# A change to a kernel

A Trainium2 kernel in Tile for eight cores. Each change is traced through the code before it is run; then its result is given, and at the end why.

## The inputs

From the reference program:

~~~python
kernel_name = 'mk_seq_preln_d1_jaxref_r4_45ac32'
~~~

The reference program's inputs, by name, type and shape, before any split over the cores:

~~~text
L0_attn_x: bfloat16 [2, 2048, 256]
L0_attn_W_B: bfloat16 [16, 256]
L0_attn_W_C: bfloat16 [16, 256]
L0_attn_W_dt1: bfloat16 [64, 256]
L0_attn_W_dt2: bfloat16 [256, 64]
L0_attn_b_dt2: bfloat16 [256]
L0_attn_log_A: bfloat16 [256, 16]
L0_attn_D_skip: bfloat16 [256]
L0_ffn_Wr: bfloat16 [256, 8]
L0_ffn_br: bfloat16 [8]
L0_ffn_W1: bfloat16 [8, 256, 1024]
L0_ffn_b1: bfloat16 [8, 1024]
L0_ffn_W2: bfloat16 [8, 1024, 256]
L0_ffn_b2: bfloat16 [8, 256]
~~~

## The kernel

This version passes the check below.

~~~python
from contextlib import ExitStack
import concourse.bass as bass
import concourse.tile as tile
from concourse import mybir
from concourse.libnrt import PhysicalAddress, get_dma_mask_from_physical, logical_to_physical_core_id
A = mybir.ActivationFunctionType
OP = mybir.AluOpType
AX = mybir.AxisListType
F32 = mybir.dt.float32
F16 = mybir.dt.float16
BF = mybir.dt.bfloat16
PSUM = bass.MemoryType.PSUM
GROUP = [list(range(8))]
A2A = "R P S F -> S P R F"
T, D, N, R, E, H = 2048, 256, 16, 64, 8, 1024
NB = 4
TB = T // NB
KB = TB // 128
CAP = 128
QUARTER = ("core_b", "hbm")
def input_shard_spec():
    return {
        "L0_attn_x": ("core_a", None, None),
        "L0_attn_W_dt2": (QUARTER, None),
        "L0_attn_b_dt2": (QUARTER,),
        "L0_attn_log_A": (QUARTER, None),
        "L0_attn_D_skip": (QUARTER,),
    }
def bc(ap, axis, n):
    v = ap.unsqueeze(axis)
    return v.broadcast_to([n if i == axis else d for i, d in enumerate(v.shape)])
def kernel(tc, ins, outs):
    nc = tc.nc
    out = outs[0]
    x = ins["L0_attn_x"]
    V, S, G, PE = nc.vector, nc.scalar, nc.gpsimd, nc.tensor
    with (
        tc.manual_schedule(),
        tc.tile_pool(name="const", bufs=1) as cp,
        tc.tile_pool(name="wts", bufs=1) as wp,
        tc.tile_pool(name="keep", bufs=1) as kp,
        tc.tile_pool(name="ptp", bufs=1, space=PSUM) as ptp,
        tc.tile_pool(name="pdw", bufs=2, space=PSUM) as pdw,
    ):
        xt = [kp.tile([128, KB, D], BF, name=f"xt{j}") for j in range(NB)]
        xo = [kp.tile([128, KB, 64], BF, name=f"xo{j}") for j in range(NB)]
        wst = cp.tile([32, D], BF, name="wst")
        wdt1 = cp.tile([64, D], BF, name="wdt1")
        wd2 = cp.tile([64, R], BF, name="wd2")
        la = cp.tile([128, N], BF, name="la")
        lat = cp.tile([8, 128], BF, name="lat")
        wd2T = cp.tile([64, 128], BF, name="wd2T")
        bdt = cp.tile([128, 1], BF, name="bdt")
        dsk = cp.tile([64, 1], BF, name="dsk")
        logA = ins["L0_attn_log_A"]
        S.preload_act_table_set("natural_log_exp_and_others")
        xsrc = x[0, :, :].rearrange("(j k p) d -> j p k d", j=NB, p=128)
        nc.sync.dma_start(out=xt[0][:, 0:2], in_=xsrc[0][:, 0:2])
        nc.sync.dma_start(out=xt[0][:, 2:4], in_=xsrc[0][:, 2:4])
        nc.scalar.dma_start(out=la[0:64, :], in_=logA[:, :])
        nc.gpsimd.dma_start(out=la[64:128, :], in_=logA[:, :])
        nc.scalar.dma_start(out=wdt1[:], in_=ins["L0_attn_W_dt1"][:, :])
        nc.scalar.dma_start(out=wst[0:16, :], in_=ins["L0_attn_W_B"][:, :])
        nc.scalar.dma_start(out=wst[16:32, :], in_=ins["L0_attn_W_C"][:, :])
        nc.gpsimd.dma_start(out=wd2[:], in_=ins["L0_attn_W_dt2"][:, :])
        pid = nc.sync.partition_id()
        dq = pid % 4
        def load_xo(j):
            src = x[0, j * TB:(j + 1) * TB, bass.ds(dq * 64, 64)].rearrange("(k p) d -> p k d", p=128)
            nc.sync.dma_start(out=xo[j][:], in_=src)
        load_xo(0)
        xq = kp.tile([128, NB - 1, D], BF, name="xq")
        xqs = x[0, TB:, :].rearrange("(j k p) d -> k p j d", j=NB - 1, p=128)
        nc.sync.dma_start(out=xq[:], in_=xqs[bass.ds(dq, 1)].rearrange("o p j d -> (o p) j d"))
        nc.sync.dma_start(out=xt[1][:], in_=xsrc[1])
        nc.sync.dma_start(out=lat[:], in_=logA[:, :].flatten().rearrange("(i p) -> i p", p=128))
        for h in range(2):
            nc.sync.dma_start(out=bdt[64 * h:64 * h + 64], in_=ins["L0_attn_b_dt2"][:].unsqueeze(1))
        nc.sync.dma_start(out=dsk[:], in_=ins["L0_attn_D_skip"][:].unsqueeze(1))
        load_xo(1)
        zz = cp.tile([128, 512], F16, name="zz")
        V.memset(zz[:], 0.0)
        vp = V.partition_id()
        ones = cp.tile([128, 128], F32, name="ones")
        idf = cp.tile([128, 128], F32, name="idf")
        G.memset(ones[:], 1.0)
        G.affine_select(out=idf[:], in_=ones[:], compare_op=OP.is_equal, fill=0.0, base=0,
                        pattern=[[-1, 128]], channel_multiplier=1)
        idb = cp.tile([128, 128], BF, name="idb")
        idh = cp.tile([128, 128], F16, name="idh")
        nidh = cp.tile([128, 128], F16, name="nidh")
        id2 = cp.tile([128, 64], F32, name="id2")
        G.tensor_copy(idb[:], idf[:])
        G.tensor_copy(idh[:], idf[:])
        G.tensor_tensor(id2[:], idf[:, 0:64], idf[:, 64:128], OP.add)
        eps = cp.tile([128, 1], F32, name="eps")
        V.memset(eps[:], 1e-5)
        wbr = cp.tile([128, 2, 128], BF, name="wbr")
        wcr = cp.tile([128, 2, 128], BF, name="wcr")
        wdt = cp.tile([128, 2, 128], F16, name="wdt")
        selA = cp.tile([128, 64, N], F16, name="selA")
        ysel = cp.tile([128, 8, 128], F16, name="ysel")
        ninv = cp.tile([128, 128], F16, name="ninv")
        w_all = [kp.tile([128, 2 + 2 * TB], F16, name=f"w_all{i}") for i in range(8)]
        for i in range(8):
            G.memset(w_all[i][:, 0:2], 0.0)
        stq = kp.tile([128, NB - 1, 6], F32, name="stq")
        mvq = kp.tile([128, NB - 1, 2], F32, name="mvq")
        rnq = kp.tile([128, NB - 1, 2], F32, name="rnq")
        rna = kp.tile([128, 8, NB - 1, 2], F32, name="rna")
        rnb = kp.tile([128, KB, NB - 1, 2], F32, name="rnb")
        xd = [kp.tile([128, TB], F16, name=f"xd{j}") for j in range(2)]
        x1 = kp.tile([128, NB, D], F32, name="x1")
        xn2 = kp.tile([128, NB, D], F16, name="xn2")
        oh = kp.tile([128, NB, E], F16, name="oh")
        dest = kp.tile([128, NB], F32, name="dest")
        perm = [[kp.tile([128, 4 * CAP], F16, name=f"perm{j}{s}") for s in range(2)] for j in range(NB)]
        xs = [kp.tile([128, 2, 2 * CAP], BF, name=f"xs{s}") for s in range(4)]
        most8 = kp.tile([128, E], F32, name="most8")
        cmx = kp.tile([128, 16], F32, name="cmx")
        wr = cp.tile([64, 4, E], BF, name="wr")
        nws = cp.tile([128, E], F32, name="nws")
        brb = cp.tile([128, E], BF, name="brb")
        iota8 = cp.tile([128, E], mybir.dt.uint32, name="iota8")
        capE = cp.tile([128, E], F32, name="capE")
        iotaE = cp.tile([128, E], F16, name="iotaE")
        iot = cp.tile([128, E * CAP], F16, name="iot")
        pad = cp.tile([128, 512], F16, name="pad")
        selo = cp.tile([128, 2, 64], F16, name="selo")
        iop = cp.tile([128, E], F32, name="iop")
        tri = cp.tile([128, 128], F16, name="tri")
        onh = cp.tile([128, 128], F16, name="onh")
        onb = cp.tile([64, 128], BF, name="onb")
        w1 = wp.tile([128, E, 2, H], BF, name="w1")
        w2 = wp.tile([128, E, 8, D], BF, name="w2")
        b1p = wp.tile([8, H], BF, name="b1p")
        b1T = wp.tile([128, 8, E], F32, name="b1T")
        b2b = wp.tile([128, E, D], BF, name="b2b")
        def load_experts(parts, gate):
            for u in parts:
                e = u // 2
                w, src = ((w2, "L0_ffn_W2") if u % 2 else (w1, "L0_ffn_W1"))
                if gate:
                    G.memset(w[0:1, e, 0, 0:1], 0.0)
                nc.sync.dma_start(out=w[:, e], in_=ins[src][e].rearrange("(k p) h -> p k h", p=128))
        with (
            tc.tile_pool(name="wk", bufs=2) as wk,
            tc.tile_pool(name="hot", bufs=4) as hot,
        ):
            wm = {}
            def warm(n, tag=None):
                if tag not in wm:
                    wm[tag] = (ptp.tile([128, 512], F32, name="pwm", tag=tag) if tag else
                               pdw.tile([128, 512], F32, name="pwm", tag="pw"))
                for _ in range(n):
                    PE.matmul(wm[tag][:], zz[:, 0:128], zz[:], start=True, stop=True)
            def late_consts():
                io = dict(channel_multiplier=0, base=0, allow_small_or_imprecise_dtypes=True)
                G.iota(iota8[:], pattern=[[1, E]], **io)
                G.iota(capE[:], pattern=[[CAP, E]], base=CAP, channel_multiplier=0, allow_small_or_imprecise_dtypes=True)
                G.iota(iotaE[:], pattern=[[1, E]], **io)
                G.memset(onh[:], 1.0)
                G.memset(onb[:], 1.0)
                G.affine_select(out=tri[:], in_=onh[:], compare_op=OP.is_gt, fill=0.0, base=0,
                                pattern=[[1, 128]], channel_multiplier=-1)
                G.iota(iot[:], pattern=[[1, E * CAP]], **io)
                G.iota(iop[:], pattern=[[CAP, E]], base=0, channel_multiplier=1, allow_small_or_imprecise_dtypes=True)
            def own_channels():
                for k in range(2):
                    V.tensor_copy(selo[:, k], pad[:, bass.ds((vp % 4) * 64 + (192 - 128 * k), 64)])
            def late_consts2():
                lc = ptp.tile([128, 512], F32, name="lc", tag="rt")
                pb1 = lc[:, 0:32].bitcast(BF).rearrange("p (a e) -> p a e", e=E)
                for hb in range(8):
                    PE.transpose(pb1[:, hb], b1p[:, hb * 128:(hb + 1) * 128], idb[0:8, 0:8])
                pws = lc[:, 64:64 + E]
                for q in range(4):
                    PE.matmul(pws, onb[:], wr[:, q], start=q == 0, stop=q == 3)
                S.copy(b1T[:], pb1)
                S.activation(nws[:], pws, A.Copy, scale=-1.0)
            def wprep1():
                p2 = ptp.tile([64, 64], BF, name="pw2", tag="py")
                PE.transpose(p2[:], wd2[:], idb[0:64, 0:64])
                S.copy(wd2T[:].rearrange("p (a r) -> p a r", a=2), bc(p2[:], 1, 2))
            def wprep1a():
                pwc = ptp.tile([128, 2, 128], F32, name="pwc", tag="pj")
                for k in range(2):
                    PE.matmul(pwc[:, k], wdt1[:, k * 128:(k + 1) * 128], wd2T[:], start=True, stop=True)
                S.copy(wdt[:], pwc[:])
                p = pdw.tile([128, 2, 32], BF, name="pw", tag="pa")
                for k in range(2):
                    PE.transpose(p[:, k, :], wst[:, k * 128:(k + 1) * 128], idb[0:32, 0:32])
                wtp["p"] = p
            def wprep1b():
                p = wtp["p"]
                S.copy(wbr[:].rearrange("p k (r n) -> p k r n", n=N), bc(p[:, :, 0:16], 2, 8))
            def wprep1c():
                S.copy(wcr[:].rearrange("p k (r n) -> p k r n", n=N), bc(wtp["p"][:, :, 16:32], 2, 8))
            wtp = {}
            Aq = cp.tile([128, N], F32, name="Aq")
            nA = cp.tile([128, N], F32, name="nA")
            inv = cp.tile([64, N], F32, name="inv")
            Ap = cp.tile([128, 8], F32, name="Ap")
            d8 = cp.tile([128, 8], F32, name="d8")
            def wprep2():
                S.activation(Aq[:], la[:], A.Exp)
                G.tensor_scalar(nA[:], Aq[:], -1.0, None, OP.mult)
                G.tensor_tensor(selA[:], bc(id2[:], 2, N), bc(nA[:], 1, 64), OP.mult)
                G.tensor_scalar(nidh[:], idf[:], -1.0, None, OP.mult)
            def wprep3():
                V.tensor_scalar(inv[:], Aq[0:64], -1.0, 1e-8, OP.mult, OP.add)
                V.tensor_reduce(d8[:], idf[:].rearrange("p (a n) -> p a n", n=N), AX.X, OP.add)
                V.tensor_scalar(Ap[:], Ap[:], -1.0, 1e-8, OP.mult, OP.add)
                V.reciprocal(inv[:], inv[:])
                V.reciprocal(Ap[:], Ap[:])
                V.tensor_scalar(inv[:], inv[:], -1.0, None, OP.mult)
                for i in range(8):
                    G.tensor_scalar(ysel[:, i, 8 * i:8 * i + 8], d8[:], Ap[:, i:i + 1], None, OP.mult)
            def wprep3a():
                p = pdw.tile([128, 8], BF, name="pw4", tag="pa")
                PE.transpose(p[:], lat[:], idb[0:8, 0:8])
                S.activation(Ap[:], p[:], A.Exp)
            def wprep4():
                p = ptp.tile([16, 64], F32, name="pw3", tag="rt")
                PE.transpose(p[:], inv[:], idf[0:64, 0:64])
                S.copy(ninv[0:16, 0:64], p[:])
            blk = [dict() for _ in range(NB)]
            stx = tc.collective(replica_groups=GROUP, shared_outs=[rna[:]], sems=1)
            stc = stx.__enter__()
            def p0(j, ks):
                B = blk[j]
                if ks[0] == 0:
                    B["st"] = wk.tile([128, KB, 6], F32, name="st")
                    B["mv"] = wk.tile([128, KB, 2], F32, name="mv")
                for k in ks:
                    V.bn_stats(B["st"][:, k], xt[j][:, k])
                for k in ks:
                    V.bn_aggr(B["mv"][:, k], B["st"][:, k])
            def rsqrt(o, v):
                S.activation(o, v, A.Ln, bias=eps[:])
                S.activation(o, o, A.Exp, scale=-0.5)
            def p1(j, ks=range(KB)):
                B = blk[j]
                if ks[0] == 0:
                    B["rs"] = wk.tile([128, KB], F32, name="rs")
                    B["nm"] = wk.tile([128, KB], F32, name="nm")
                c = slice(ks[0], ks[-1] + 1)
                rsqrt(B["rs"][:, c], B["mv"][:, c, 1])
            def p1b(j, ks=range(KB)):
                B = blk[j]
                c = slice(ks[0], ks[-1] + 1)
                V.scalar_tensor_tensor(B["nm"][:, c], B["mv"][:, c, 0], -1.0, B["rs"][:, c], OP.mult, OP.mult)
            def stat1():
                for k in range(NB - 1):
                    V.bn_stats(stq[:, k], xq[:, k])
            def stat1b():
                for k in range(NB - 1):
                    V.bn_aggr(mvq[:, k], stq[:, k])
            def stat2():
                rsqrt(rnq[:, :, 0], mvq[:, :, 1])
            def stat3():
                V.scalar_tensor_tensor(rnq[:, :, 1], mvq[:, :, 0], -1.0, rnq[:, :, 0], OP.mult, OP.mult)
                inc = stc.remote_dma_broadcast_einops(rna[:].rearrange("p r j s -> p r (j s)"),
                                                      rnq[:].rearrange("p j s -> p (j s)"),
                                                      remote_sem=stc.sems[0], repeat="R p f -> S p R f")
                stc.wait_inc(stc.sems[0], inc, acquire=[rna[:]])
                stx.__exit__(None, None, None)
            def stat4():
                V.tensor_copy(rnb[:], rna[:].rearrange("p (b q) j s -> p b q j s", b=2)[:, bass.ds(vp // 4, 1)]
                              .rearrange("p o q j s -> p (o q) j s"))
                for j in range(1, NB):
                    blk[j]["rs"] = rnb[:, :, j - 1, 0]
                    blk[j]["nm"] = rnb[:, :, j - 1, 1]
            def p2(j, ks=range(KB)):
                B = blk[j]
                if ks[0] == 0:
                    B["xn"] = wk.tile([128, KB, D], F16, name="xn")
                for k in ks:
                    xnorm(j, k, V if j == 2 or j == 1 and k < 1 else S)
            def xnorm(j, k, eng):
                B = blk[j]
                rs, nm = B["rs"][:, k:k + 1], B["nm"][:, k:k + 1]
                if eng is S:
                    S.activation(B["xn"][:, k], xt[j][:, k], A.Identity, bias=nm, scale=rs)
                else:
                    eng.tensor_scalar(B["xn"][:, k], xt[j][:, k], rs, nm, OP.mult, OP.add)
            def xonorm(j, k, eng):
                B = blk[j]
                rs, nm = B["rs"][:, k:k + 1], B["nm"][:, k:k + 1]
                if eng is S:
                    S.activation(B["xon"][:, k], xo[j][:, k], A.Identity, bias=nm, scale=rs)
                else:
                    eng.tensor_scalar(B["xon"][:, k], xo[j][:, k], rs, nm, OP.mult, OP.add)
            def xo_turn(j, copy):
                B = blk[j]
                if j:
                    po = ptp.tile([64, TB], F32, name="po", tag="rt" if j == 1 else "pj")
                    for k in range(2):
                        PE.matmul(po[:], selo[:, k], B["xnT"][k][:], start=k == 0, stop=k == 1)
                else:
                    po = ptp.tile([64, TB], F16, name="po", tag="pj")
                    for k in range(KB):
                        PE.transpose(po[:, k * 128:(k + 1) * 128], B["xon"][:, k], idh[:])
                B["xoT"] = wk.tile([64, TB], F16, name="xoT")
                copy(B["xoT"][:], po[:])
                B["xrep"] = wk.tile([128, 8, TB], F16, name="xrep")
                for i in range(8):
                    nc.sync.dma_start(out=B["xrep"][:, i], in_=bc(B["xoT"][8 * i:8 * i + 8, :], 1, 16))
            def p3(j):
                B = blk[j]
                B["xnT"] = [wk.tile([128, TB], F16, name=f"xnT{h}") for h in range(2)]
                if j:
                    pt = ptp.tile([128, 2, TB], F16, name="pt", tag="tp")
                    pts = [pt[:, 0], pt[:, 1]]
                else:
                    pts = [ptp.tile([128, TB], F16, name=f"pt{h}", tag=t)[:] for h, t in enumerate(("tp", "rt"))]
                for k in range(KB):
                    for h in range(2):
                        PE.transpose(pts[h][:, k * 128:(k + 1) * 128], B["xn"][:, k, h * 128:(h + 1) * 128], idh[:])
                for h in range(2):
                    (V.tensor_copy if j == 0 and h else S.copy)(B["xnT"][h][:], pts[h])
                if j == 0:
                    wprep1b()
                    xo_turn(j, V.tensor_copy)
            def loads(j):
                if j == 0:
                    for t in range(2, NB):
                        nc.sync.dma_start(out=xt[t][:], in_=xsrc[t])
                        load_xo(t)
                    nc.sync.dma_start(out=wr[:], in_=ins["L0_ffn_Wr"][:, :].rearrange("(q c) e -> c q e", c=64))
                    nc.sync.dma_start(out=brb[:], in_=ins["L0_ffn_br"][:].partition_broadcast(128))
                    nc.sync.dma_start(out=b1p[:], in_=ins["L0_ffn_b1"][:, :])
                    nc.sync.dma_start(out=b2b[:], in_=ins["L0_ffn_b2"][:, :].partition_broadcast(128))
            def proj(j, wsrc, name):
                B = blk[j]
                pb = ptp.tile([128, TB], F32, name="pb", tag="rt" if j == 1 and name == "Br" else "pj")
                for k in range(2):
                    PE.matmul(pb[:], wsrc[:, k], B["xnT"][k][:], start=k == 0, stop=k == 1)
                B[name] = wk.tile([128, TB], F16, name=name)
                (V.tensor_copy if j == 0 and name == "Br" else S.copy)(B[name][:], pb[:])
            def p5(j):
                B = blk[j]
                pr = ptp.tile([128, TB], F32, name="pr", tag="tp")
                for k in range(2):
                    PE.matmul(pr[:], wdt[:, k], B["xnT"][k][:], start=k == 0, stop=k == 1)
                B["xd"] = xd[j % 2]
                ab = wk.tile([128, TB], F32, name="ab")
                S.activation(ab[64:128], pr[64:128], A.Abs, bias=bdt[64:128])
                S.activation(ab[64:128], ab[64:128], A.Exp, scale=-1.0)
                S.activation(B["xd"][64:128], ab[64:128], A.Ln, bias=1.0)
                if j:
                    S.activation(B["xd"][0:64], pr[0:64], A.Relu, bias=bdt[0:64])
                else:
                    proj(0, wbr, "Br")
                    V.tensor_scalar(B["xd"][0:64], pr[0:64], bdt[0:64], 0.0, OP.add, OP.max)
            def p7(j):
                B = blk[j]
                CB = wk.tile([128, TB], F16, name="CB")
                (V if j <= 1 else G).tensor_tensor(CB[:], B["Br"][:], B["Cr"][:], OP.mult)
                B["CB"] = CB
            def p8(j):
                B = blk[j]
                pc = ptp.tile([128, TB], F32, name="pc", tag="rt" if j else "pj")
                PE.matmul(pc[:], ninv[:], B["CB"][:], start=True, stop=True)
                B["m"] = wk.tile([64, TB], F16, name="m")
                B["pcd"] = wk.tile([64, TB], F16, name="pcd")
                S.activation(B["pcd"][:], pc[0:64], A.Identity, bias=dsk[:])
            def p9(j):
                B = blk[j]
                V.tensor_tensor(B["m"][:], B["pcd"][:], B["xoT"][:], OP.mult)
            stp = [dict() for _ in range(8 * NB)]
            def st_w(s):
                j, i = divmod(s, 8)
                o = 2 + (j % 2) * TB
                (V if s < 2 else G).tensor_tensor(w_all[i][:, o:o + TB], blk[j]["xrep"][:, i], blk[j]["Br"][:], OP.mult)
            def st_pa(s):
                j, i = divmod(s, 8)
                pa = pdw.tile([128, TB], F32, name="pa", tag="pa")
                PE.matmul(pa[:], selA[:, 8 * i:8 * i + 8, :].rearrange("p a n -> p (a n)"), blk[j]["xd"][:], start=True, stop=True)
                stp[s]["a"] = hot.tile([128, TB], F32, name="a")
                S.activation(stp[s]["a"][:], pa[:], A.Exp)
            def st_dw(s):
                j, i = divmod(s, 8)
                o = 2 + (j % 2) * TB
                stp[s]["pw"] = pw = pdw.tile([128, TB], F32, name="pw", tag="pw")
                PE.matmul(pw[:], idh[:], w_all[i][:, o:o + TB], start=True, stop=False)
                if j:
                    PE.matmul(pw[:, 0:1], idh[:], stp[s - 8]["g"][:, TB - 1:TB], start=False, stop=False)
                if j and j % 2 == 0:
                    PE.matmul(pw[:, 0:1], nidh[:], w_all[i][:, 1 + 2 * TB:2 + 2 * TB], start=False, stop=False)
                    PE.matmul(pw[:, 1:TB], nidh[:], w_all[i][:, o:o + TB - 1], start=False, stop=True)
                else:
                    PE.matmul(pw[:], nidh[:], w_all[i][:, o - 1:o - 1 + TB], start=False, stop=True)
            def st_scan(s):
                j, i = divmod(s, 8)
                g = wk.tile([128, TB], F16, name=f"g{i}")
                stp[s]["g"] = g
                V.tensor_tensor_scan(g[:], stp[s]["pw"][:], stp[s]["a"][:],
                                     0.0, OP.add, OP.mult)
            def st_q(s):
                j, i = divmod(s, 8)
                stp[s]["q"] = hot.tile([128, TB], F16, name="q")
                (G if i in (2, 5) and s not in (5, 10) or s in (8 * NB - 2, 8 * NB - 4, 8 * NB - 5) else V).tensor_tensor(stp[s]["q"][:], stp[s]["g"][:], blk[j]["Cr"][:], OP.mult)
            def st_y(s):
                j, i = divmod(s, 8)
                if i == 0:
                    blk[j]["py"] = ptp.tile([128, TB], F32, name="py", tag="py")
                py = blk[j]["py"]
                PE.matmul(py[:], ysel[:, i], stp[s]["q"][:], start=i == 0, stop=i == 7)
                if i == 3:
                    for k in range(KB):
                        PE.matmul(py[0:64, k * 128:(k + 1) * 128], xo[j][:, k], idb[:], start=False, stop=False, skip_group_check=True)
                    PE.matmul(py[:], idh[0:64, :], blk[j]["m"][:], start=False, stop=False)
            def fin(j):
                B = blk[j]
                snd = wk.tile([64, 8, 64], F16, name="snd")
                S.copy(snd[:], B["py"][0:64, :].rearrange("c (i r) -> c r i", r=8))
                B["snd"] = snd
            def open_a2a(j):
                B = blk[j]
                B["rcv"] = wk.tile([64, 8, 64], F16, name="rcv")
                B["ccx"] = tc.collective(replica_groups=GROUP, shared_outs=[B["rcv"][:]], sems=1)
                B["cc"] = B["ccx"].__enter__()
            def send_a2a(j):
                B = blk[j]
                inc = B["cc"].remote_dma_broadcast_einops(B["rcv"][:], B["snd"][:], remote_sem=B["cc"].sems[0],
                                                          rearrange=A2A)
                B["inc"] = inc
            def wait_a2a(j):
                B = blk[j]
                B["cc"].wait_inc(B["cc"].sems[0], B["inc"], acquire=[B["rcv"][:]])
                B["ccx"].__exit__(None, None, None)
            def r0(j):
                B = blk[j]
                rt = ptp.tile([128, 512], F32, name="rt", tag="rt")
                B["px"] = px = rt[:, 0:128].bitcast(F16)
                B["pl"] = pl = rt[:, 128:136]
                if j == NB - 1:
                    rt = ptp.tile([128, 512], F32, name="rt2", tag="pj")
                B["pp"] = rt[:, 136:152].rearrange("p (a e) -> p a e", a=2)
                for b in range(2):
                    o = slice(64 * b, 64 * b + 64)
                    for q in range(4):
                        PE.transpose(px[o, q * 64:(q + 1) * 64], B["rcv"][:, 4 * b + q], idh[0:64, 0:64])
                for b in range(2):
                    o = slice(64 * b, 64 * b + 64)
                    for q in range(4):
                        PE.matmul(pl[o], B["rcv"][:, 4 * b + q], wr[:, q], start=q == 0, stop=q == 3)
            def r0b(j):
                B = blk[j]
                B["st2"] = wk.tile([128, 6], F32, name="st2")
                B["mv2"] = wk.tile([128, 2], F32, name="mv2")
                V.bn_stats(B["st2"][:], B["px"])
                V.bn_aggr(B["mv2"][:], B["st2"][:])
            def r1(j):
                B = blk[j]
                B["t1"] = wk.tile([128, E], F32, name="t1")
                V.scalar_tensor_tensor(B["t1"][:], nws[:], B["mv2"][:, 0:1], B["pl"], OP.mult, OP.add)
                B["rs2"] = rs2 = wk.tile([128, 1], F32, name="rs2")
                rsqrt(rs2[:], B["mv2"][:, 1:2])
                S.copy(x1[:, j], B["px"])
            def r2(j):
                B = blk[j]
                B["lg"] = wk.tile([128, E], F32, name="lg")
                V.scalar_tensor_tensor(B["lg"][:], B["t1"][:], B["rs2"][:], brb[:], OP.mult, OP.add)
                nm2 = wk.tile([128, 1], F32, name="nm2")
                V.scalar_tensor_tensor(nm2[:], B["mv2"][:, 0:1], -1.0, B["rs2"][:], OP.mult, OP.mult)
                S.activation(xn2[:, j], B["px"], A.Identity, bias=nm2[:], scale=B["rs2"][:])
            def r2b(j):
                B = blk[j]
                B["mx"] = wk.tile([128, 8], F32, name="mx")
                B["mi"] = wk.tile([128, 8], mybir.dt.uint32, name="mi")
                V.max(B["mx"][:], B["lg"][:])
            def r2c(j):
                B = blk[j]
                V.max_index(B["mi"][:], B["mx"][:], B["lg"][:])
            def r2d(j):
                V.tensor_tensor(oh[:, j], iota8[:], bc(blk[j]["mi"][:, 0], 1, E), OP.is_equal)
            def r3(j):
                B = blk[j]
                pt2 = blk[j]["pp"]
                pp = pt2[:, 0]
                if j == NB - 1:
                    for k in range(NB):
                        PE.matmul(pt2[:, 1], onh[:], oh[:, k], start=k == 0, stop=k == NB - 1)
                PE.matmul(pp, onh[:], iotaE[:], start=True, stop=False)
                for k in range(j):
                    PE.matmul(pp, onh[:], oh[:, k], start=False, stop=False)
                PE.matmul(pp, tri[:], oh[:, j], start=False, stop=True)
            def r3b(j):
                B = blk[j]
                B["t0"] = wk.tile([128, E], F32, name="t0")
                V.tensor_tensor(B["t0"][:], B["pp"][:, 0], capE[:], OP.is_ge)
            def r3c(j):
                t0 = blk[j]["t0"]
                V.scalar_tensor_tensor(t0[:], t0[:], -4096.0, blk[j]["pp"][:, 0], OP.mult, OP.add)
            def r3d(j):
                t0 = blk[j]["t0"]
                V.scalar_tensor_tensor(t0[:], t0[:], 1.0, oh[:, j], OP.mult, OP.mult, accum_out=dest[:, j:j + 1])
                if j == NB - 1:
                    S.copy(most8[:], blk[j]["pp"][:, 1])
            def r4(j):
                for s in range(2):
                    V.tensor_scalar(perm[j][s][:], iot[:, s * 4 * CAP:(s + 1) * 4 * CAP], dest[:, j:j + 1], None, OP.is_equal)
            pxs = {}
            def x_early(s):
                for h in range(2):
                    pxs[s, h] = p = pdw.tile([128, 4 * CAP], F32, name=f"pxs{s}{h}", tag="pa" if s == 0 else "pw")
                    for j in range(NB - 1):
                        PE.matmul(p[:], xn2[:, j, h * 128:(h + 1) * 128], perm[j][s][:],
                                  start=j == 0, stop=False)
            def x_last():
                j = NB - 1
                warm(3, "py")
                for s in range(2):
                    for h in range(2):
                        PE.matmul(pxs[s, h][:], xn2[:, j, h * 128:(h + 1) * 128], perm[j][s][:],
                                  start=False, stop=True)
                for s in range(4):
                    for h in range(2):
                        (S.copy if h else V.tensor_copy)(xs[s][:, h], pxs[s // 2, h][:, (s % 2) * 2 * CAP:(s % 2 + 1) * 2 * CAP])
            todo = {}
            mid = {}
            def atm(s, f, *args):
                mid.setdefault(s, []).append(lambda: f(*args))
            def at(s, f, *args):
                todo.setdefault(s, []).append(lambda: f(*args))
            for j in range(NB):
                o = 8 * j
                if j:
                    n = [0, 0, 0, 0] + [o + k for k in (-9, -7, -7, -5, -4, 0, 0, -7)]
                    if j == 1:
                        n = [0, 0, 0, 0, 2, 3, 4, 3, 5, 0, 0, 3]
                        at(0, stat4)
                        at(0, p2, j, [0, 1])
                        at(1, p2, j, [2, 3])
                    else:
                        at(o - 11, p2, j, [0, 1])
                        at(o - 10, p2, j, [2, 3])
                    at(n[4], p3, j)
                    at(n[4] + 1, xo_turn, j, S.copy)
                    at(n[6], proj, j, wbr, "Br")
                    at(n[7], p5, j)
                    at(n[8], proj, j, wcr, "Cr")
                at(o + (0 if j else 1), p7, j)
                at(o + 2, p8, j)
                at(o + 4, p9, j)
                at(o + 4, open_a2a, j)
                at(o + 10, fin, j)
                at(o + 11, send_a2a, j)
                at(o + (12 if j < 2 else 11), wait_a2a, j)
                if j == NB - 1:
                    at(o + 7, warm, 5, "pj")
                    at(o + 11, x_early, 0)
                    at(o + 13, x_early, 1)
                    at(o + 14, warm, 2, "py")
                    at(o + 16, S.preload_act_table_set, "gelu_apprx_tanh_and_others")
                    at(o + 17, x_last)
                r = ((r0, 14, 1), (r0b, 15, 1), (r1, 15), (r2, 16, 1), (r2b, 16), (r2c, 16), (r2d, 17, 1), (r3, 17),
                     (r3b, 18, 1), (r3c, 18, 1), (r3d, 18, 1), (r4, 19))
                if j == NB - 2:
                    r = ((r0, 12), (r0b, 13, 1), (r1, 13), (r2, 14), (r2b, 14), (r2c, 14), (r2d, 14), (r3, 15),
                         (r3b, 16), (r3c, 16), (r3d, 16), (r4, 17))
                elif j >= NB - 2:
                    k = j - NB + 2
                    r = ((r0, 12), (r0b, 12), (r1, 13), (r2, 14), (r2b, 14), (r2c, 14), (r2d, 14), (r3, 16 - k),
                         (r3b, 16 - k), (r3c, 16 - k), (r3d, 16 - k), (r4, 17 - k))
                for f, t, *m in r:
                    (atm if m else at)(o + t, f, j)
            at(6, late_consts2)
            at(3, load_experts, range(0, 3), False)
            at(12, load_experts, range(3, 8), True)
            at(20, load_experts, range(8, 13), True)
            at(28, load_experts, range(13, 16), True)
            NS = 8 * NB
            stages = ((3, st_w), (2, st_pa), (1, st_dw), (0, st_scan), (-1, st_q), (-3, st_y))
            blk[0]["xn"] = wk.tile([128, KB, D], F16, name="xn")
            blk[0]["xon"] = wk.tile([128, KB, 64], F16, name="xon")
            warm(9)
            wprep2()
            late_consts()
            G.memset(ysel[:], 0.0)
            G.memset(ninv[:], 0.0)
            G.memset(pad[:], 0.0)
            G.tensor_copy(pad[:, 192:320], idf[:])
            p0(0, [0, 1])
            V.bn_stats(blk[0]["st"][:, 2], xt[0][:, 2])
            p1(0, [0, 1])
            p1b(0, [0, 1])
            V.bn_stats(blk[0]["st"][:, 3], xt[0][:, 3])
            for k in (2, 3):
                V.bn_aggr(blk[0]["mv"][:, k], blk[0]["st"][:, k])
            xnorm(0, 0, S)
            wprep1()
            xnorm(0, 1, V)
            xonorm(0, 0, V)
            xonorm(0, 1, V)
            p1(0, [2, 3])
            p1b(0, [2, 3])
            wprep1a()
            xnorm(0, 2, V)
            xnorm(0, 3, V)
            xonorm(0, 2, S)
            xonorm(0, 3, S)
            warm(2)
            p3(0)
            wprep3a()
            stat1()
            p5(0)
            stat1b()
            stat2()
            wprep1c()
            wprep3()
            stat3()
            warm(6)
            st_w(0)
            st_w(1)
            st_pa(0)
            st_dw(0)
            st_pa(1)
            st_w(2)
            own_channels()
            proj(0, wcr, "Cr")
            loads(0)
            todo.setdefault(0, []).append(wprep4)
            for s in range(0, NS + 19):
                for off, f in stages:
                    if max(0, off) <= s + off < NS:
                        f(s + off)
                    if f is st_scan:
                        for h in mid.get(s, []):
                            h()
                for f in todo.get(s, []):
                    f()
        with (
            tc.tile_pool(name="mk", bufs=1) as mk,
            tc.tile_pool(name="mw", bufs=2) as mw,
        ):
            yb = [mk.tile([128, D], BF, name=f"yb{j}") for j in range(NB)]
            ev = [mk.tile([128, 8, D], BF, name=f"ev{j}") for j in range(NB)]
            def store(j):
                for b in range(2):
                    rows = out[b, j * TB:(j + 1) * TB, :].rearrange("(i r) d -> i r d", r=8)
                    (nc.sync if b else nc.scalar).dma_start(out=rows, in_=ev[j][b * 64:(b + 1) * 64])
            def gather_all():
                with tc.collective(replica_groups=GROUP, shared_outs=[e[:] for e in ev], sems=NB,
                                   alternate_barrier_sems=True) as cc:
                    for j in range(NB):
                        inc = cc.remote_dma_broadcast_einops(ev[j][:], yb[j][:], remote_sem=cc.sems[j],
                                                             repeat="R p f -> S p R f")
                        cc.wait_inc(cc.sems[j], inc, acquire=[ev[j][:]])
                for j in range(NB):
                    store(j)
            def gather_fast():
                with tc.collective(replica_groups=GROUP, shared_outs=[e[:] for e in ev], sems=NB,
                                   alternate_barrier_sems=True) as cc:
                    for arm in tc.SwitchCoreId([mybir.EngineType.Pool], n=128):
                        r = arm.logical % 8
                        phys = logical_to_physical_core_id(arm.logical - r, 0, trn_type="TRN2")
                        to = PhysicalAddress.from_phys(phys, node_id=0)
                        mask = get_dma_mask_from_physical(arm.pa.phys, phys)
                        assert to.rid == arm.pa.rid and mask.bit_count() == (16 if r < 4 else 8)
                        for j in range(NB):
                            cc.remote_dma(ev[j][:, r], yb[j][:], remote_sem=cc.sems[j], pid=to.pnc,
                                          routing_id=to.rid, dma_engine_mask=mask)
                        if r == 0:
                            for j in range(NB):
                                cc.wait_inc(cc.sems[j], 4 * 16 + 4 * 8, acquire=[ev[j][:]])
                    for j in range(NB):
                        store(j)
            def slots():
                V.tensor_scalar(db[:], bc(dest[:], 2, 128), -1.0, None, OP.max)
            def drows(pg):
                pdr = pdw.tile([128, NB, 128], F32, name="pdr", tag="pw")
                for j in range(NB):
                    PE.matmul(pdr[:, j], db[:, j], idh[:], start=True, stop=True)
                S.copy(drow[:], pdr[:].rearrange("p a b -> p (a b)"))
            def turned(permT, e):
                V.tensor_scalar(permT[:, e], drow[:], iop[:, e:e + 1], None, OP.is_equal)
            def ffn(pg, ys, permT, step):
                hgs = {}
                def layer1(e):
                    hgs[e] = [mw.tile([128, 4, CAP], BF, name=f"hg{u}") for u in range(2)]
                    for u in range(2):
                        ph = ptp.tile([128, 4, CAP], F32, name="ph", tag=("tp", "pj", "py", "rt")[2 * (e % 2) + u])
                        hb1 = mw.tile([128, 4, CAP], F32, name=f"hb1{u}")
                        for h4 in range(4):
                            hb = 4 * u + h4
                            for k in range(2):
                                PE.matmul(ph[:, h4], w1[:, e, k, hb * 128:(hb + 1) * 128],
                                          xs[e // 2][:, k, (e % 2) * CAP:(e % 2 + 1) * CAP], start=k == 0, stop=k == 1)
                        V.tensor_tensor(hb1[:], ph[:], bc(b1T[:, 4 * u:4 * u + 4, e], 2, CAP), OP.add)
                        S.activation(hgs[e][u][:], hb1[:], A.Gelu_apprx_tanh)
                def layer2(e):
                    pys = pdw.tile([128, D], F32, name="pys", tag="pa")
                    for hb in range(8):
                        PE.matmul(pys[0:CAP], hgs[e][hb // 4][:, hb % 4], w2[:, e, hb], start=hb == 0, stop=hb == 7)
                    V.tensor_tensor(ys[0:CAP, e], pys[0:CAP], b2b[0:CAP, e], OP.add)
                for e in range(E + 2):
                    if e < E:
                        layer1(e)
                    step(e, False)
                    if e >= 2:
                        for t in {E: (E - 2, E - 1), E + 1: ()}.get(e, (e - 2,)):
                            turned(permT, t)
                        layer2(e - 2)
                    step(e, True)
            def back(pg, ys, permT, j, es, last):
                if es[0] == 0:
                    if last and j >= 2:
                        pus[j] = ptp.tile([128, D], F32, name="pu", tag=("tp", "pj")[j - 2])[:]
                    else:
                        pus[j] = pdw.tile([128, D], F32, name="pu", tag="pw")[:]
                pu = pus[j]
                for e in es:
                    PE.matmul(pu, permT[0:CAP, e, j * 128:(j + 1) * 128], ys[0:CAP, e], start=e == 0,
                              stop=e == E - 1)
                if es[-1] == E - 1:
                    V.tensor_tensor(yb[j][:] if last else x1[:, j], pu, x1[:, j], OP.add)
            pus = {}
            pg = None
            ys = mk.tile([128, E, D], F16, name="ys")
            permT = mk.tile([128, E, NB * 128], F16, name="permT")
            db = mk.tile([128, NB, 128], F16, name="db")
            drow = mk.tile([128, NB * 128], F16, name="drow")
            cmi = mk.tile([128, 1], mybir.dt.int32, name="cmi")
            cma = mk.tile([128, 8, 16], F32, name="cma")
            cmm = mk.tile([128, 1], F32, name="cmm")
            for j in range(NB):
                G.memset(ev[j][:], 0.0)
            def step(e, after):
                if e == 1 and not after:
                    drows(pg)
                    V.tensor_reduce(cmx[:], bc(most8[:], 1, 16), AX.X, OP.max)
                    with tc.collective(replica_groups=GROUP, shared_outs=[cma[:]], sems=1) as cc:
                        inc = cc.remote_dma_broadcast_einops(cma[:], cmx[:], remote_sem=cc.sems[0],
                                                             repeat="R p f -> S p R f")
                        cc.wait_inc(cc.sems[0], inc, acquire=[cma[:]])
                if e == E + 1 and after:
                    back(pg, ys, permT, 0, range(0, 7), True)
                    back(pg, ys, permT, 1, range(0, 4), True)
                    back(pg, ys, permT, 0, [7], True)
                    back(pg, ys, permT, 1, range(4, 8), True)
                    back(pg, ys, permT, 2, range(0, 8), True)
                    back(pg, ys, permT, 3, range(0, 8), True)
            slots()
            ffn(pg, ys, permT, step)
            gather_fast()
            V.tensor_reduce(cmm[:], cma[:].rearrange("p r f -> p (r f)"), AX.X, OP.max)
            V.tensor_copy(cmi[:], cmm[:])
            most = nc.values_load(cmi[0:1, 0:1], min_val=0, max_val=T)
            with tc.If(most > CAP):
                a = mk.tile([128, NB], F32, name="a")
                dst = mk.tile([128, NB], F32, name="dst")
                rank = mk.tile([128, NB], F32, name="rank")
                V.tensor_scalar(a[:], dest[:], 0.0, 4096.0, OP.is_lt, OP.mult)
                V.tensor_tensor(dst[:], a[:], dest[:], OP.add)
                io8 = mk.tile([128, E], F16, name="io8")
                V.tensor_scalar(io8[:], capE[:], float(-CAP), None, OP.add)
                for j in range(NB):
                    t8 = mw.tile([128, E], F32, name="t8")
                    V.scalar_tensor_tensor(t8[:], io8[:], -1.0, oh[:, j], OP.mult, OP.mult, accum_out=rank[:, j:j + 1])
                V.tensor_tensor(rank[:], rank[:], dst[:], OP.add)
                ys2 = mk.tile([128, E, D], F16, name="ys2")
                permT2 = mk.tile([128, E, NB * 128], F16, name="permT2")
                def extra():
                    V.tensor_scalar(rank[:], rank[:], float(-CAP), None, OP.add)
                    V.tensor_scalar(dst[:], dst[:], float(-CAP), None, OP.add)
                    V.tensor_scalar(a[:], rank[:], 0.0, -4096.0, OP.is_lt, OP.mult)
                    V.tensor_tensor(dest[:], a[:], dst[:], OP.add)
                    V.tensor_scalar(a[:], rank[:], float(CAP), -4096.0, OP.is_ge, OP.mult)
                    V.tensor_tensor(dest[:], a[:], dest[:], OP.add)
                    for j in range(NB):
                        r4(j)
                    for s in range(2):
                        for h in range(2):
                            px = pdw.tile([128, 4 * CAP], F32, name="px", tag="pw")
                            for j in range(NB):
                                PE.matmul(px[:], xn2[:, j, h * 128:(h + 1) * 128], perm[j][s][:],
                                          start=j == 0, stop=j == NB - 1)
                            for t in range(2):
                                (S.copy if h else V.tensor_copy)(xs[2 * s + t][:, h], px[:, t * 2 * CAP:(t + 1) * 2 * CAP])
                    slots()
                    drows(pg)
                    ffn(pg, ys2, permT2, lambda e, after: None)
                    for j in range(NB):
                        back(pg, ys2, permT2, j, range(E), False)
                extra()
                with tc.If(most > 2 * CAP):
                    extra()
                    with tc.If(most > 3 * CAP):
                        extra()
                for j in range(NB):
                    back(pg, ys, permT, j, range(E), True)
                gather_all()
~~~

## The check

Each version is built for the chip and then run in the instruction-level simulator with its race detector on. The run must end, and the outputs must be finite and agree with the reference within bounds. A version can fail by a data race, a semaphore race, a deadlock, NaN or inf, wrong values, a read of memory that it has not written, or a refusal by the build. The simulator fills memory that was never written with NaN and refuses most reads of bytes that still belong to an earlier tile. Tile gives a tile its slot at its first write; tiles of one tag take their slots in the order in which the code first writes them, while other ready work may be reordered; a deadlock over slots is found when the kernel is built. The race detector takes semaphore waits and drains, with what follows from them, as order. Queue order serves between TensorE's matmuls and transposes, except in the row-tile case below; on another engine it does not order a compute instruction's write after an earlier compute instruction's read, whatever the distance. It also counts as data races, when nothing orders them, two engines on one PSUM bank and 32-partition quadrant, reads included; two matmuls from different row tiles of one tiling mode into one bank and quadrant; and two Pool instructions in which different Q7 cores both read or both write the same 16 partitions, the cores being counted from each operand's start partition. A wait on an engine's compute instruction covers its earlier compute instructions. Most reads of SBUF or PSUM bytes last written under another tensor's name are refused, padding included.

## Change 1, to the kernel above

~~~diff
--- before.py
+++ after.py
@@ -399,7 +399,7 @@
                                      0.0, OP.add, OP.mult)
             def st_q(s):
                 j, i = divmod(s, 8)
-                stp[s]["q"] = hot.tile([128, TB], F16, name="q")
+                stp[s]["q"] = hot.tile([128, TB], F16, name=f"q{s % 2}")
                 (G if i in (2, 5) and s not in (5, 10) or s in (8 * NB - 2, 8 * NB - 4, 8 * NB - 5) else V).tensor_tensor(stp[s]["q"][:], stp[s]["g"][:], blk[j]["Cr"][:], OP.mult)
             def st_y(s):
                 j, i = divmod(s, 8)
@@ -414,7 +414,12 @@
             def fin(j):
                 B = blk[j]
                 snd = wk.tile([64, 8, 64], F16, name="snd")
-                S.copy(snd[:], B["py"][0:64, :].rearrange("c (i r) -> c r i", r=8))
+                src = B["py"][0:64, :].rearrange("c (i r) -> c r i", r=8)
+                if j < NB - 1:
+                    S.copy(snd[:], src)
+                else:
+                    V.tensor_copy(snd[:, 0:5], src[:, 0:5])
+                    S.copy(snd[:, 5:8], src[:, 5:8])
                 B["snd"] = snd
             def open_a2a(j):
                 B = blk[j]
@@ -550,7 +555,7 @@
                 at(o + 11, send_a2a, j)
                 at(o + (12 if j < 2 else 11), wait_a2a, j)
                 if j == NB - 1:
-                    at(o + 7, warm, 5, "pj")
+                    at(o + 10, warm, 1, "pj")
                     at(o + 11, x_early, 0)
                     at(o + 13, x_early, 1)
                     at(o + 14, warm, 2, "py")
@@ -560,7 +565,7 @@
                      (r3b, 18, 1), (r3c, 18, 1), (r3d, 18, 1), (r4, 19))
                 if j == NB - 2:
                     r = ((r0, 12), (r0b, 13, 1), (r1, 13), (r2, 14), (r2b, 14), (r2c, 14), (r2d, 14), (r3, 15),
-                         (r3b, 16), (r3c, 16), (r3d, 16), (r4, 17))
+                         (r3b, 19), (r3c, 19), (r3d, 19), (r4, 19))
                 elif j >= NB - 2:
                     k = j - NB + 2
                     r = ((r0, 12), (r0b, 12), (r1, 13), (r2, 14), (r2b, 14), (r2c, 14), (r2d, 14), (r3, 16 - k),
~~~

### Trace

1. Hunks in order.
 - `st_q`: name `"q"` becomes `f"q{s % 2}"` in pool `hot` (`bufs=4`), tile [128, 512] F16, 1024 bytes a partition.
 - `fin`: for j = 3 the single `S.copy` of `py` into `snd` becomes `V.tensor_copy` on r 0:5 and `S.copy` on r 5:8. PSUM tag `py`, SBUF tag `snd`.
 - Warm matmuls: 5 on tag `pj` at trip 31 become 1 at trip 34.
 - Schedule for j = 2: `r3b`, `r3c`, `r3d` move from 32 to 35 and `r4` from 33 to 35. This touches `rt`, `t0`, `dest` and `perm[2]`.

2. The q tiles. With no explicit tag, the name separates tiles: `g{i}`, `xnT{h}` and the `bufs=1` lists `xt{j}`, `w_all{i}` all live side by side this way. So `q0` and `q1` each own four slots. Trip s = 0 has `st_q(0)` skipped because off is -1; trip 1 writes q0, trip 2 writes q1, and `st_y(0)` reads q0 at trip 3. In a middle trip such as 20, q19 (tag q1) is written and q17 read. The last write is q31 at trip 32 and its read is at trip 34. Ordering is looser than before and nothing is lost. The price is 4 × 1024 = 4096 more bytes per partition. Does it fit? The sum follows, padded to 32 bytes.

3. Pool `const`.
 - wst 512, wdt1 512, wd2 128, la 32, lat 256, wd2T 256, bdt 32, dsk 32: 1760.
 - zz 1024, ones 512, idf 512, idb 256, idh 256, nidh 256, id2 256, eps 32: 3104.
 - wbr, wcr, wdt 1536, selA 2048, ysel 2048, ninv 256: 5888.
 - wr 64, five small ones (nws, brb, iota8, capE, iotaE) 160, iot 2048, pad 1024, selo 256, iop 32, tri, onh, onb 768: 4352.
 - Aq, nA, inv 192, Ap, d8 64: 256.
 - Total 15360.

4. Pool `wts`: w1 32768, w2 32768, b1p 2048, b1T 256, b2b 4096: 71936.

5. Pool `keep`.
 - xt 8192, xo 2048, xq 1536, w_all 8 × 2080 (1026 × 2 = 2052 padded) = 16640: 28416.
 - stq 96, mvq 32, rnq 32, rna 192, rnb 96: 448.
 - xd 2048, x1 4096, xn2 2048, oh 64, dest 32: 8288.
 - perm 8192, xs 4096, most8 32, cmx 64: 12384.
 - Total 49536. The three pools together hold 136832.

6. Pool `wk`, one buffer.
 - st 96, mv, rs, nm 96, xn 2048, xon 512: 2752.
 - xoT 1024, xrep 8192, xnT0 and xnT1 2048, Br and Cr 2048: 13312, running 16064.
 - ab 2048, CB, m, pcd 3072, g0 to g7 8192, snd and rcv 2048: 15360, running 31424.
 - st2, mv2, t1, rs2, lg, nm2, mx, mi, t0: 288, giving 31712.
 - Two buffers: 63424.

7. Pool `hot`. Before the change: a 4 × 2048 = 8192 and q 4096, so 12288. The total before is 136832 + 63424 + 12288 = 212544. The Trainium skill's page on SBUF gives 224 KiB active less 16 KiB of descriptor scratch, 208 KiB = 212992 bytes. The passing code therefore sits 448 bytes below that limit, which agrees with its passing. After the change the sum is 216640, or 3648 bytes over.

8. Could the excess vanish? `wk` and `hot` are open together inside the one `with`, and `cp`, `wp`, `kp` are open around it, so nothing is released before `hot` is needed. The later `mk` and `mw` pools are opened after these close and cannot lend room. Padding is not the cause: only w_all's 28-byte paddings and small tiles are affected, far below 3648 bytes. The tag `q` no longer exists, so its 4096 bytes are already replaced in the count (8192 for q0 and q1). For the sum to fit, at least 3648 bytes would have to be miscounted, and the only limit above 208 KiB is 224 KiB without the scratch, which the skill says is reserved. Finding: no space for the pool at build.

9. The split `fin(3)`. Would V and S read one bank at the same time? `src` is [64, 8, 64]; the slices [64, 5, 64] and [64, 3, 64] match `snd`. Both engines read bank `py`, quadrants 0 and 1. Tile serialises two engines on one bank of one tensor, and `r0b`/`r1` read `px` with V and S the same way, so S runs after V. Both writes precede `send_a2a(3)` at 35 through the tracked `snd`. VectorE reads PSUM fp32 and writes F16 to SBUF, which is legal. The slot of `snd` from j = 1 was sent at trip 19 and its collective waited at 20. No fault here.

10. The warm tile. Tag `pj` for j = 3 is last used by `proj(3, wcr, "Cr")` at trip 20; the next user is `rt2`, first written by `r3(3)` at 39. A write at 34 falls between them, and `zz` was written by `V.memset`. Order holds.

11. The moved routing steps. `r3(2)` writes `pp` at 31 in a `rt` tile. Now that tile must live until `r3c(2)` at 35. The next `rt` writer is `r0(3)` at 36; `p8(3)` was at 26, ahead of `r0(2)` at 28. No slot cycle forms. At trip 35 the j = 2 entries were registered first, so `r3b`, `r3c`, `r3d`, `r4` precede `x_early(0)`, which reads `perm[2]`. `dest` column 2 is written before `r4(2)` reads it. `t0` for j = 3 comes at 39. That closes on the registration order of `at`.

12. Weighing. The schedule moves and the split evacuation hold on the printed code. The doubled q tags overrun SBUF by 3648 bytes on any schedule, and this meets the build before any run. The remaining doubt is the exact usable limit. The forecast is a refusal for lack of space.

Verdict before the run: the build refuses it (chance of passing: 8 in 100).

### Result

The version was refused by the build.

~~~text
ValueError: Not enough space for pool "hot" with 16 kb per partition, max_allocated=0 in MemoryType.SB. There was 12.28125 kb per partition left
Pool allocated at kernel.py:170
~~~

## Trying a fix

Step 7 found it: `q0` and `q1` take four slots each, so `hot` asks 16 kb where 12.28125 kb is left, 3808 bytes short. The repair must keep both names with two slots each; `wk` has `bufs=2`, and printed code shows no per-tile count.

~~~diff
--- before.py
+++ after.py
@@ -400,5 +400,5 @@
             def st_q(s):
                 j, i = divmod(s, 8)
-                stp[s]["q"] = hot.tile([128, TB], F16, name=f"q{s % 2}")
+                stp[s]["q"] = wk.tile([128, TB], F16, name=f"q{s % 2}")
                 (G if i in (2, 5) and s not in (5, 10) or s in (8 * NB - 2, 8 * NB - 4, 8 * NB - 5) else V).tensor_tensor(stp[s]["q"][:], stp[s]["g"][:], blk[j]["Cr"][:], OP.mult)
             def st_y(s):
~~~

`wk` grows by 4096 bytes and `hot` shrinks to 8192; 12576 - 4096 leaves 8480, so it fits with 288 spare. A slot written by `st_q(s)` at trip s + 1 was last read by `st_y(s - 4)` at trip s - 1, the same reuse distance as the original four slots, so no slot cycle. The split `fin(3)` and the moved routing have not yet been run and are the remaining risk, a small one. Chance of passing: 88 in 100.

The patched version passed the check.

The run confirms that everything fits and that the split `fin(3)`, the lone warm matmul and the moved routing steps pass together; none was tested alone, and the patched version was not run on a chip. The patch cures the shortage but gives up the change's doubled depth: four q buffers again, not eight. "The repair must keep both names with two slots each" is too strong: freeing 3808 bytes elsewhere would also do.

## Why change 1 failed

The rule that decides the case is Tile's: tiles of one tag share `bufs` slots, and the default tag follows the name, so an index in the name multiplies the slots. The limit comes from the message. Before the change the single q tag kept `hot` at 12288 bytes, which fitted with 288 to spare. The other hunks of the change add no SBUF bytes.

On a chip. The build refuses this version, so no program exists and nothing reaches a chip.

The trace in hindsight. The forecast was right, and step 2 with the sum of steps 3 to 7 decided it. Recounted, the printed tiles give 200256 bytes used before `hot`, but the message leaves 12576, where a limit of 212992 would leave 12736: 160 bytes are either taken by something that is not a printed tile or missing from that limit, and the message does not say which.

Step 7, "448 bytes below that limit": the true slack is 288. Step 7, "3648 bytes over", repeated in steps 8 and 12: the shortage is 3808.

The usable limit of 212992 bytes rested on the Trainium skill's approximate 208 KiB, and the result settles that doubt for the verdict. Steps 9 to 11, on the split copy, the warm tile and the moved routing steps, name no second fault. The patched version keeps those lines and passed.

To carry over. When a tile's name that serves as its tag gains an index, multiply the number of added tags by `bufs` and the tile size, then add up the SBUF of all pools open at once. In a nearly full kernel, a count of the printed tiles can miss the real room by a little, as by 160 bytes here; the build's message gives the exact room.
